# A change to a kernel

A Trainium2 kernel in raw Bass. Each change is traced through the code before it is run; then its result is given, and at the end why.

## The inputs

From the reference program:

~~~python
kernel_name = 'mk_macaron_d1_jaxref_r8_beb9ea'
_drawn_inputs = setup_inputs
def setup_inputs(seed: int=0):
    np.random.seed(seed)
    _w = jnp.asarray
    def _L0_attn_setup():
        import jax, jax.numpy as jnp
        import numpy as np
        D_MODEL = 128
        N_HEAD = 16
        HEAD_DIM = D_MODEL // N_HEAD
        EPS = 1e-06
        B, T = (4, 128)
        def _eml(x, agg, eps=EPS):
            return jnp.log(jnp.abs(x) + eps) - jnp.log(agg + eps)
        def _split_heads(t):
            b, s, _ = t.shape
            return t.reshape(b, s, N_HEAD, HEAD_DIM).transpose(0, 2, 1, 3)
        key = jax.random.key(seed)
        k0, k1, k2, k3 = jax.random.split(key, 4)
        x = jax.random.normal(k0, (B, T, D_MODEL), dtype=jnp.float32)
        bound = 0.1 / np.sqrt(D_MODEL)
        w_qkv = jax.random.uniform(k1, (3 * D_MODEL, D_MODEL), jnp.float32, -bound, bound)
        w_ky = jax.random.uniform(k2, (D_MODEL, D_MODEL), jnp.float32, -bound, bound)
        w_proj = jax.random.uniform(k3, (D_MODEL, D_MODEL), jnp.float32, -bound, bound)
        return {'x': x, 'w_qkv': w_qkv, 'w_ky': w_ky, 'w_proj': w_proj}
    _L0_attn_in = _L0_attn_setup()
    def _L0_ffn_setup():
        import jax, jax.numpy as jnp
        import numpy as np
        S, N, D, F, E = (256, 8, 128, 512, 8)
        STD = 0.02
        key = jax.random.key(seed)
        ks = jax.random.split(key, 5)
        x = jax.random.normal(ks[0], (S, N, D), dtype=jnp.float32)
        Wg = jax.random.normal(ks[1], (E, D), dtype=jnp.float32) * STD
        W1 = jax.random.normal(ks[2], (E, F, D), dtype=jnp.float32) * STD
        b1 = jnp.zeros((E, F), dtype=jnp.float32)
        W2 = jax.random.normal(ks[3], (E, D, F), dtype=jnp.float32) * STD
        b2 = jnp.zeros((E, D), dtype=jnp.float32)
        return {'x': x, 'Wg': Wg, 'W1': W1, 'b1': b1, 'W2': W2, 'b2': b2}
    _L0_ffn_in = _L0_ffn_setup()
    _d = {'L0_attn_x': _L0_attn_in['x'], 'L0_attn_w_qkv': _L0_attn_in['w_qkv'], 'L0_attn_w_ky': _L0_attn_in['w_ky'], 'L0_attn_w_proj': _L0_attn_in['w_proj'], 'L0_ffn_Wg': _L0_ffn_in['Wg'], 'L0_ffn_W1': _L0_ffn_in['W1'], 'L0_ffn_b1': _L0_ffn_in['b1'], 'L0_ffn_W2': _L0_ffn_in['W2'], 'L0_ffn_b2': _L0_ffn_in['b2']}
    _x0 = _d['L0_attn_x']
    _d['L0_attn_x'] = jax.random.normal(jax.random.fold_in(jax.random.key(seed), 1), (4, 512, 128), dtype=_x0.dtype)
    del _x0
    return _d
def setup_inputs(seed=0):
    import zlib
    import numpy as np
    out = dict(_drawn_inputs(seed))
    spreads = {'L0_ffn_b1': (0.0, 0.8), 'L0_ffn_b2': (0.0, 0.457)}
    factors = {'L0_attn_w_qkv': 8.0,
     'L0_attn_w_ky': 8.0,
     'L0_attn_w_proj': 8.0,
     'L0_ffn_Wg': 2.965,
     'L0_ffn_W1': 5.925,
     'L0_ffn_W2': 5.367}
    for name, (base, spread) in spreads.items():
        noise = np.random.default_rng([zlib.crc32(name.encode()), seed]).standard_normal(out[name].shape)
        drawn = base * np.exp(spread * noise) if base else spread * noise
        out[name] = jnp.asarray(drawn.astype(out[name].dtype))
    for name, factor in factors.items():
        out[name] = (out[name] * factor).astype(out[name].dtype)
    return out
~~~

## The kernel

This version passes the check below. Parts that the changes do not touch are left out, as marked.

~~~python
import numpy as np
import concourse.bass as bass
from concourse import mybir
from contextlib import ExitStack
P = 128
NT = 16
NB, TB = 4, 4
SEQ = TB * P
E, F = 8, 512
FC = F // P
W1_W = F + FC
RING = 4
NS = NT + E - 1
H, HD = 16, 8
HP = H // 2
TERMS = 3
# ... lines 17 to 19 left out
KROWS = HD * PRODUCTS
EXP_AND_LN = 6
EPS = 1e-6
LN_EPS = 1e-5
SCALE = float(1.0 / np.sqrt(HD))
CLIP = 15.0 / SCALE
MASKED = -3.0e4
STEPS = NB * HP
LAG = HP + 4
# ... lines 29 to 35 left out
QUAD = 32
PJ_BANK = 4
SLOTS = (slice(0, 2), slice(2, 4), slice(4, 6))
TWO_SLOTS = LAG
AV_BANK = 6
QV_BANK = 6
# ... lines 42 to 48 left out
R_AT = A_AT + 1
Q_AT = R_AT + 1
# ... lines 51 to 53 left out
T_AT = N_AT + 1
P_AT = T_AT + 1
X_AT = P_AT + 1
END_STEP = (NB - 1) * HP + X_AT + 2
LN_PARTS = ((0, 0, 2), (0, 2, 4), (1, 0, 1), (1, 1, 4), (2, 0, 3), (2, 3, 4))
PROJECTIONS = ((0, 0), (1, 0), (2, 0), (0, 1), (1, 1), (2, 1), (0, 2), (0, 3), (1, 2), (1, 3), (2, 2), (2, 3))
STACKS = ((0, 1), (1, 2), (2, 3), (3, 4), (4, 5), (5, 6), (6, 8), (8, 10), (10, 12))
# ... lines 61 to 70 stand in the diff
    return v - 3 if v % 2 == 1 and 0 <= v - 3 < STEPS else None
def fills_before(s):
    return 3 * min(s, STEPS) + 3 * max(0, min(s - LAG, STEPS))
def a_fill(s, g):
    return fills_before(s) + (2 * g + 1 if s >= LAG else g)
# ... lines 76 to 82 left out
def build(nc, x_in, wattn_in, wg_in, w1_in, w2_in, b2_in, out):
    f32, bf16, u32, i32 = mybir.dt.float32, mybir.dt.bfloat16, mybir.dt.uint32, mybir.dt.int32
    ALU, ACT, AX = mybir.AluOpType, mybir.ActivationFunctionType, mybir.AxisListType.X
    ds = bass.ds
    ctx = ExitStack()
    with ctx:
        def sb(name, shape, dt=f32):
            return ctx.enter_context(nc.sbuf_tensor(name, shape, dt))
        def sem(name):
            return ctx.enter_context(nc.semaphore(name))
        X = sb("X", [P, NT, P])
        R1 = sb("R1", [P, 8192])
        W1 = R1[:, 0:RING * W1_W].rearrange("p (r n) -> p r n", r=RING)
        W2 = R1[:, RING * W1_W:RING * W1_W + E * F]
        XN2 = R1[:, 0:2048].rearrange("p (n d) -> p n d", n=NT)
# ... lines 98 to 104 left out
        OT = R1[:, 7488:8000]
        QREM = OT
        stats = R1[:, 8000:8096].rearrange("p (n s) -> p n s", n=NT)
        mv = R1[:, 8096:8128].rearrange("p (n s) -> p n s", n=NT)
        lnt = R1[:, 8128:8192].rearrange("p (k n) -> p k n", k=4)
# ... lines 110 to 115 left out
        XS = R3[:, 0:NS * 2 * P].rearrange("p (s d) -> p s d", s=NS)
        YO = R3[:, 18048:18048 + NS * P].rearrange("p (s d) -> p s d", s=NS)
        TC = R3[:, 20992:20992 + NT * TERMS * NS // 2].bitcast(bf16)\
            .rearrange("p (n k s) -> p n k s", n=NT, k=TERMS)
        XN1 = R3[:, 5912:5912 + NT * P].rearrange("p (n d) -> p n d", n=NT)
        XNT1 = R3[:, 10496:12544]
        RH = R3[:, 22528:23552].bitcast(bf16).rearrange("p (n r) -> p n r", n=NT)
        TH = R3[:, 23552:23552 + NT * NS // 2].bitcast(bf16).rearrange("p (n s) -> p n s", n=NT)
        TI = R3[:, 23744:23744 + NT * NS].bitcast(bf16).rearrange("p (n k s) -> p n k s", n=NT, k=2)
        HT = R3[:, 8960:9984].rearrange("p (r n) -> p r n", r=2)
        B2 = R3[:, 12544:12544 + E * P]
        XT = R3[:, 14784:15808].rearrange("p (r n) -> p r n", r=2)
        T3 = R3[:, 16384:24576]
        sh = T3[:, 0:128].rearrange("p (n e) -> p n e", n=NT)
        ex = T3[:, 128:256].rearrange("p (n e) -> p n e", n=NT)
        cand = T3[:, 256:384].rearrange("p (n e) -> p n e", n=NT)
        posm = T3[:, 384:512].rearrange("p (n e) -> p n e", n=NT)
# ... lines 133 to 136 left out
        mx, cmin, ssum, posf = (T3[:, 896 + 16 * k:912 + 16 * k] for k in range(4))
        cnt, nt, bst, bend = (T3[:, 960 + 8 * k:968 + 8 * k] for k in range(4))
        mapf = T3[:, 1000:1000 + NS]
        oh = T3[:, 1024:1092].bitcast(bf16).rearrange("p (n e) -> p n e", n=NT + 1)
        full, rowno, first, tile = (T3[:, 1100 + 16 * k:1116 + 16 * k] for k in range(4))
        token, other = (T3[:, 1170 + 30 * k:1170 + 30 * k + NS] for k in range(2))
        source = T3[:, 1230:1230 + NS].bitcast(u32)
        fullm = T3[:, 1260:1516].rearrange("p (n j) -> p n j", n=NT)
        firstm = T3[:, 1520:1648].rearrange("p (n e) -> p n e", n=NT)
        QT = sb("QT", [P, NT, P])
        VF = sb("V", [P, NT * H * (HD + 1) + QUAD])
        V = VF[:, 0:NT * H * (HD + 1)].rearrange("p (n h c) -> p n h c", n=NT, h=H)
# ... lines 149 to 153 left out
        CL3 = sb("CL3", [P, 2, SEQ])
        CL = [CL3] + [R2[:, 1536 + a:1536 + a + 2 * n].rearrange("p (r n) -> p r n", r=2)
# ... lines 156 to 161 stand in the diff
        MA = sb("MA", [P, SEQ + P])
        MB = sb("MB", [P, 5 * P], i32)
        utri = sb("utri", [P, P], bf16)
        onesb = sb("onesb", [P, P], bf16)
        em8 = sb("em8", [P, E])
        rows = sb("rows", [P, P])
        number = sb("number", [P, 1])
        j128 = sb("j128", [P, NT])
        lower8 = sb("lower8", [P, E, E])
# ... lines 171 to 178 left out
        spare = sb("spare", [P, NS])
        dest = sb("dest", [P, NS], u32)
        emap = sb("emap", [P, NS], u32)
        PS = ctx.enter_context(nc.psum_tensor("PS", [P, 8, 512], f32))
        rows_d = nc.dram_tensor("rows_d", (NT * P, 2 * P), f32, kind="Internal").ap()
# ... lines 184 to 189 stand in the diff
        s_b = sem("biases_loaded")
        s_xb = sem("biased_rows_ready")
        s_row = sem("rows_in_tile_ready")
        s_rh = sem("row_onehot_ready")
        s_rhv = sem("row_onehot_of_dve_ready")
# ... lines 195 to 198 left out
        s_c0 = sem("const_fill")
        s_c = sem("consts_ready")
        s_dve = sem("dve_chain")
        s_var = sem("variance_ready")
        s_std = sem("std_ready")
        s_xn = sem("xn_ready")
        s_tp = sem("xnt_transposed")
        s_xnt = sem("xnt_copied")
        s_sc = sem("scores_ready")
        s_sh = sem("shifted_scores")
        s_ex = sem("exp_scores")
        s_oh = sem("onehot_ready")
        s_rk = sem("ranks_ready")
# ... lines 212 to 227 left out
        s_xr = sem("residual_ready")
# ... lines 229 to 235 left out
        s_qc = sem("q_copied")
        s_vc = sem("v_copied")
# ... lines 238 to 250 left out
        s_aot = sem("av_out_of_psum")
        s_aotp = sem("av_transposed")
        s_ao = sem("av_copied")
# ... lines 254 to 264 left out
        s_pr = sem("attn_projected")
# ... lines 266 to 273 left out
        def spread(a, axis, n):
            shape = list(a.shape)
            shape[axis] = n
            return a.broadcast_to(shape)
        def ckf(b):
            return ck[:, b % 2, :, :].rearrange("p i h -> p (i h)")
        block = ctx.enter_context(nc.Block())
        def rows_of(terms, term):
# ... lines 282 to 295 stand in the diff
                sp.dma_start(W1[:, k, :], w1_in[ds(e, 1), :, :].rearrange("o p n -> p (o n)"))\
                    .then_inc(s_w1[k], 16)
            def slots(r):
                sp.wait_ge(s_pos, r + 1)
                with sp.Fori(0, NS // RING - 1) as g:
# ... lines 301 to 305 left out
            def store_x(b):
                sp.dma_start(rows_d[b * SEQ:(b + 1) * SEQ, P:2 * P].rearrange("(n p) d -> p n d", p=P),
                             X[:, b * TB:(b + 1) * TB, :]).then_inc(s_xnd, 16)
            def store_xn(k, b):
                sp.wait_ge(s_xn, NT * k + TB * (b + 1))
                sp.dma_start(rows_d[b * SEQ:(b + 1) * SEQ, 0:P].rearrange("(n p) d -> p n d", p=P),
                             XN1[:, b * TB:(b + 1) * TB, :]).then_inc(s_xnd, 16)
            for b in range(NB):
                sp.wait_ge(s_x[b], 16)
# ... lines 315 to 320 stand in the diff
                sp.dma_start(X[:, b * TB:(b + 1) * TB, :],
                             x_d[b * SEQ:(b + 1) * SEQ, :].rearrange("(n p) d -> p n d", p=P))\
                    .then_inc(s_xg[b], 16)
            def stack(i, terms=(0, 1, 2)):
                m0, m1 = STACKS[i]
                which, b0 = PROJECTIONS[m0]
                dst = (QS, YS, KS)[which]
                for term in terms:
                    sp.wait_ge((s_hi, s_mid, s_lo)[term], m1)
# ... lines 330 to 333 left out
            def scaled_q_stack(b):
# ... lines 335 to 338 left out
                for term, ready in enumerate((s_qhi, s_qmid, s_qlo)):
                    sp.wait_ge(ready, b + 1)
# ... lines 341 to 349 left out
            for b in range(1, NB):
                scaled_q_stack(b)
            sp.wait_ge(s_pb, 6 * STEPS)
            sp.dma_start(B2, b2_in.rearrange("(o e) d -> o (e d)", o=1).broadcast_to([P, E * P])).then_inc(s_b, 16)
# ... lines 354 to 395 stand in the diff
                                   fill=MASKED, base=0, pattern=[[-1, P]], channel_multiplier=1)\
                    .then_inc(s_c, 1)
            for at in (0, P):
# ... lines 399 to 405 stand in the diff
                for n in range(n0, min(n1, POOL_ROWS[r])):
                    pool.tensor_scalar(RH[:, n, :], rows[:, :], rowno[:, n:n + 1], None,
                                       ALU.is_equal).then_inc(s_rh, 1)
            def gather(r):
                pool.wait_ge(s_src, r + 1)
                pool.wait_ge(s_xnd, 2 * 16 * NB * (r + 1))
# ... lines 412 to 423 left out
                        pool.indirect_dma_start(out, to, YO[:, s, :], None, bounds_check=NT * P - 1,
                                                oob_is_err=False).then_inc(s_out, 16)
# ... lines 426 to 431 stand in the diff
                pool.wait_ge(s_rem, m + 1)
                pool.tensor_copy(mid, REM[:, m % 2, :]).then_inc(s_mid, 1)
                pool.wait_ge(s_mid, m + 1)
                pool.tensor_tensor(lo, REM[:, m % 2, :], mid, ALU.subtract).then_inc(s_lo, 1)
# ... lines 436 to 438 left out
            def link(ins):
                done[0] += 1
                ins.then_inc(s_pool, 1)
                pool.wait_ge(s_pool, done[0])
            def agg_sums(b):
                pool.wait_ge(s_e, 2 * TB * HP * (b + 1))
# ... lines 445 to 515 left out
        def _(act):
# ... lines 517 to 520 left out
            def deviations(part):
                _, b0, b1 = LN_PARTS[part]
                act.wait_ge(s_var, part + 1)
                act.activation(lnt[:, 1, b0 * TB:b1 * TB], lnt[:, 0, b0 * TB:b1 * TB], ACT.Sqrt)\
                    .then_inc(s_std, 1)
# ... lines 526 to 533 stand in the diff
                    if c == 0 and (not isinstance(s, int) or s >= 2):
                        act.wait_ge(s_dn, s + (r * NS - 1))
                    last = act.activation(HT[:, k % 2, c * P:(c + 1) * P],
                                          PS[:, k % 2, c * P:(c + 1) * P], ACT.Gelu,
# ... lines 538 to 552 stand in the diff
                    for k in range(RING):
# ... lines 554 to 563 stand in the diff
                act.wait_ge(s_pj, m + 1)
# ... lines 565 to 567 left out
                act.activation(SP3[u][:, 0, c * SEQ:(c + 1) * SEQ], PS[:, PJ_BANK + c, :], ACT.Copy)\
# ... lines 569 to 628 left out
            for s in range(END_STEP):
# ... lines 630 to 638 left out
                if 0 <= v < STEPS:
                    logs(v, 0)
                if s < STEPS:
                    exponentials(s, 0)
                    exponentials(s, 1)
# ... lines 644 to 655 stand in the diff
            done = [0]
# ... lines 657 to 659 left out
            def settle():
                dve.wait_ge(s_dve, done[0])
            def link(ins):
                mark(ins)
                settle()
            def moments(b):
                for n in range(b * TB, (b + 1) * TB):
                    mark(dve.bn_stats(stats[:, n, :], X[:, n, :]))
# ... lines 668 to 685 stand in the diff
                    dve.tensor_scalar(xn[:, n, :], X[:, n, :], mv[:, n, 0:1], lnt[:, 2, n:n + 1],
                                      ALU.subtract, ALU.mult).then_inc(s_xn, 1)
            def layer_norm(part, xn):
                deviation(part)
                normal_rows(part, xn)
            def over_n(a, k=NT):
# ... lines 692 to 725 stand in the diff
                link(dve.reduce_sum(bst, bsm, axis=AX))
                link(dve.tensor_tensor(firstm, oh[:, 0:NT, :], over_n(bst), ALU.mult))
                link(dve.reduce_sum(first, firstm, axis=AX))
                link(dve.scalar_tensor_tensor(out=tile, in0=full, scalar=-1.0, in1=first,
                                              op0=ALU.add, op1=ALU.add))
                link(dve.tensor_tensor(TH, over_n(slot_no[:, :]), over_e(tile, NS), ALU.is_equal))
# ... lines 732 to 744 stand in the diff
                link(dve.scalar_tensor_tensor(out=other, in0=token, scalar=0.5, in1=spare[:, :],
                                              op0=ALU.is_lt, op1=ALU.mult))
                dve.scalar_tensor_tensor(out=dest[:, :], in0=token, scalar=-1.0, in1=other,
                                         op0=ALU.add, op1=ALU.add).then_inc(s_dest, 1)
                dve.wait_ge(s_ex, r + 1)
# ... lines 750 to 770 left out
            def add_bias(r, s):
# ... lines 772 to 777 left out
                dve.scalar_tensor_tensor(out=x, in0=B2[:, ds(e * P, P)], scalar=scoef[:, s:s + 1], in1=x,
                                         op0=ALU.mult, op1=ALU.add).then_inc(s_xb, 1)
            def slot_out(r, s):
                dve.wait_ge(s_xb, r * NS + s + 1)
                dve.wait_ge(s_dn, s + (r * NS + 1))
                dve.scalar_tensor_tensor(out=YO[:, s, :], in0=PS[:, s % 2 + 6, 0:P],
                                         scalar=scoef[:, s:s + 1], in1=XS[:, s, P:2 * P],
                                         op0=ALU.mult, op1=ALU.add).then_inc(s_y, 1)
            def constants():
# ... lines 787 to 793 stand in the diff
                for k in range(4):
# ... lines 795 to 797 left out
                dve.wait_ge(s_b, 16 * (r + 1))
# ... lines 799 to 804 left out
                        add_bias(r, s + 1)
# ... lines 806 to 817 stand in the diff
                dve.wait_ge(s_hi, m + 1)
                if m >= 2:
                    dve.wait_ge(s_lo, m - 1)
                dve.tensor_tensor(REM[:, c, :], PS[:, PJ_BANK + c, :], SP3[u][:, 0, c * SEQ:(c + 1) * SEQ],
                                  ALU.subtract).then_inc(s_rem, 1)
# ... lines 823 to 828 left out
            def last_term(m):
                u, c = m // 2, m % 2
                dve.wait_ge(s_mid, m + 1)
                dve.tensor_tensor(SP3[u][:, 2, c * SEQ:(c + 1) * SEQ], REM[:, c, :],
                                  SP3[u][:, 1, c * SEQ:(c + 1) * SEQ], ALU.subtract).then_inc(s_lo, 1)
# ... lines 834 to 837 left out
            deviation(3)
            for m in range(2):
                remainder(m)
            for m in range(2):
                last_term(m)
            normal_rows(3, XN2)
            remainder(2)
            for t in range(FIRST_ROWS):
                v_rows(t)
            def clip_scores(s, g):
                n = Y_N[g]
# ... lines 849 to 851 left out
                mask = MA[:, Y_MASK[g]:Y_MASK[g] + n].rearrange("p (o n) -> p o n", o=1)
# ... lines 853 to 893 left out
            def after(s):
# ... lines 895 to 899 left out
                for b in range(NB):
# ... lines 901 to 915 left out
                    if at == X_AT:
# ... lines 917 to 920 left out
                        dve.wait_ge(s_xr, b + 1)
# ... lines 922 to 924 left out
            for s in range(END_STEP):
# ... lines 926 to 928 left out
                for g in range(3):
                    if 0 <= v < STEPS:
                        abs_scores(v, g)
                    if g == 2 and leaving(v) is not None:
                        heads_out(leaving(v))
# ... lines 934 to 980 stand in the diff
                last.then_inc(s_ix, 1)
            def slot_coefficients(r):
                pe.wait_ge(s_tc, r + 1)
                for n in range(NT):
                    last = pe.matmul(PS[:, COEF_BANK, 0:TERMS * NS], RH[:, n, :], TC[:, n, :, :],
                                     start=n == 0, stop=n == NT - 1)
                last.then_inc(s_cf, 1)
            def first_transpose(r, s):
# ... lines 989 to 991 left out
                pe.transpose(PS[:, 4 + s % 2, 0:P], XS[:, s, 0:P], ident[:, :]).then_inc(s_px0, 1)
            def slot_transposes(r, g):
# ... lines 994 to 998 left out
                for s in range(4 * g, min(4 * g + 4, NS)):
                    last = pe.transpose(PS[:, 4 + g % 2, (s % 4) * P:(s % 4 + 1) * P], XS[:, s, 0:P],
# ... lines 1001 to 1016 left out
            def down(r, s):
# ... lines 1018 to 1021 left out
                for c in range(FC):
                    last = pe.matmul(PS[:, 6 + s % 2, 0:P], HT[:, s % 2, c * P:(c + 1) * P],
# ... lines 1024 to 1027 left out
            def ffn(r):
                slot_tokens(r)
                pe.wait_ge(s_pos, r + 1)
                for s in range(NS + 1):
# ... lines 1032 to 1037 left out
                    if s == 1:
                        slot_coefficients(r)
# ... lines 1040 to 1052 stand in the diff
                which, b = PROJECTIONS[m]
                if m >= 2:
# ... lines 1055 to 1058 left out
            def q_v_rows(t):
# ... lines 1060 to 1062 left out
                for k in range(2):
                    n = 2 * t + k
                    last = pe.matmul(PS[:, QV_BANK + t % 2, k * 2 * P:(k + 1) * 2 * P],
# ... lines 1066 to 1080 stand in the diff
                    pe.wait_ge(s_rem, 12)
                elif n >= 2:
                    pe.wait_ge(s_read, n - (1 if n < 3 * TWO_SLOTS else 2))
                    if n - 3 in HEADS_IN:
                        pe.wait_ge(s_ao, HEADS_IN[n - 3])
            def scores_a(s, g):
                b, hp, n = s // HP, s % HP, a_fill(s, g)
                slot_free(n)
                for i, at in Y_TILES[g]:
                    for par in range(2):
                        rows = slice(64 * par, 64 * par + KROWS)
                        last = pe.matmul(PS[:, SLOTS[slot(n)], :][:, par, at:at + (i + 1) * P],
# ... lines 1093 to 1110 left out
            def weigh(v, piece):
# ... lines 1112 to 1116 left out
                for u in (v, v + 1):
                    for par in range(2):
                        quad = QUAD * (2 * par + u % 2)
                        head = ((b * TB + j) * H + par * HP + u % HP) * (HD + 1)
                        last = pe.matmul(PS[quad:quad + QUAD, AV_BANK, j * P:SEQ],
# ... lines 1122 to 1124 left out
                last.then_inc(s_av, 1)
            def weighed_t(v):
                pe.wait_ge(s_aot, v // 2 + 1)
                slot_free(ao_fill(v + 3))
                used = ident[:, :].rearrange("p (q r) -> p q r", r=QUAD)[:, :, 0:HD + 1]
                for i in range(TB):
                    at = AO_COL + i * 4 * (HD + 1)
                    last = pe.matmul(PS[:, 2 * slot(ao_fill(v + 3)), at:at + 4 * (HD + 1)],
                                     AOT[:, i * P:(i + 1) * P], used, start=True, stop=True)
                last.then_inc(s_aotp, 1)
            def v_prefix(b, shift):
                if shift == 0:
                    if b + 1 < NB:
# ... lines 1138 to 1143 stand in the diff
                if shift == TB - 1:
                    last.then_inc(s_cv, 1)
            def after(s):
# ... lines 1147 to 1153 left out
                for b in range(NB):
                    at = s - b * HP
                    if at == Q_AT:
# ... lines 1157 to 1159 left out
                        for i in range(TB):
                            last = pe.transpose(PS[:, 7, i * P:(i + 1) * P], QT[:, b * TB + i, :],
# ... lines 1162 to 1175 left out
            for s in range(END_STEP):
# ... lines 1177 to 1183 left out
                for g in range(3):
# ... lines 1185 to 1200 left out
                    if g == (1 if s < STEPS else 2) and leaving(v + 1) is not None:
                        weigh(leaving(v + 1), 1)
                    if s % HP == C_AT % HP and 0 <= s - C_AT < STEPS:
# ... lines 1204 to 1218 stand in the diff
           L0_ffn_W2, L0_ffn_b2):
    import concourse.bacc as bacc
# ... lines 1221 to 1246 left out
~~~

## The check

Each version is built for the chip and then run in the instruction-level simulator with its race detector on. The run must end, and the outputs must be finite and agree with the reference within bounds. A version can fail by a data race, a semaphore race, a deadlock, NaN or inf, wrong values, a read of memory that it has not written, or a refusal by the build. The simulator fills memory that was never written with NaN and refuses most reads of bytes that still belong to an earlier tile. The race detector takes semaphore waits and drains, with what follows from them, as order. Queue order serves between TensorE's matmuls and transposes, except in the row-tile case below; on another engine it does not order a compute instruction's write after an earlier compute instruction's read, whatever the distance. It also counts as data races, when nothing orders them, two engines on one PSUM bank and 32-partition quadrant, reads included; two matmuls from different row tiles of one tiling mode into one bank and quadrant; and two Pool instructions in which different Q7 cores both read or both write the same 16 partitions, the cores being counted from each operand's start partition. A wait on an engine's compute instruction covers its earlier compute instructions. Most reads of SBUF or PSUM bytes last written under another tensor's name are refused, padding included.

## Change 1, to the kernel above

~~~diff
--- before.py
+++ after.py
@@ -61,10 +61,11 @@
 FIRST_PROJECTIONS = 3
 FIRST_ROWS = 2
 LN_EARLY = (NB - 1) * HP + N_AT
-TURN_EARLY = (NB - 1) * HP + P_AT
+TURN_AT = ((NB - 1) * HP + Q_AT + 8, (NB - 1) * HP + Q_AT + 9, STEPS + LAG - 1, (NB - 1) * HP + X_AT)
 ROUTE_TILES = (((0, 8), (8, 16)), ((0, 12), (12, 16)))
-SCORE_BANKS, RANK_BANKS, INDEX_BANK, COEF_BANK = (2, 3), (4, 5), 2, 3
-POOL_ROWS = (12, 8)
+SCORE_BANKS, RANK_BANKS, INDEX_BANK, COEF_BANK = ((2, 3), (3, 2)), ((4, 5), (5, 4)), 2, 3
+POOL_ROWS = (12, NT)
+TURN_BANK = ((0, 1, 0, 1), (0, 1, 0, 1), (7, 7, 0, 1))
 def part_no(r, i):
     return r * len(ROUTE_TILES[0]) + i + 1
 def leaving(v):
@@ -156,6 +157,8 @@
                       for a, n in ((0, 4 * P), (8 * P, 2 * P))]
         WA = sb("WA", [P, 5, P])
         WG = sb("WG", [P, E])
+        WC = sb("WC", [P, E])
+        shift = sb("shift", [P, NT])
         ident = sb("ident", [P, P])
         tri = sb("tri", [P, P])
         ones = sb("ones", [P, P])
@@ -184,6 +187,10 @@
         x_d = nc.dram_tensor("x_d", (NT * P + NS * P, P), f32, kind="Internal").ap()
         s_x = [sem(f"x_{b}_loaded") for b in range(NB)]
         s_wg = sem("gate_weights_loaded")
+        s_ws = sem("gate_weights_summed")
+        s_wc = sem("gate_weights_centred")
+        s_nb = sem("norm_scale_and_shift_ready")
+        s_shr = sem("shifted_scores_scaled")
         s_wa = sem("attn_weights_loaded")
         s_w1 = [sem(f"w1_ring_{k}_loaded") for k in range(RING)]
         s_w2 = sem("w2_loaded")
@@ -282,14 +289,11 @@
             return [t for t in range(len(terms)) if terms[t] == term]
         @block.sync
         def _(sp):
+            sp.dma_start(WG[:, :], wg_in).then_inc(s_wg, 16)
             for b in range(NB):
                 sp.dma_start(X[:, b * TB:(b + 1) * TB, :],
                              x_in[b * SEQ:(b + 1) * SEQ, :].rearrange("(n p) d -> p n d", p=P))\
                     .then_inc(s_x[b], 16)
-            sp.dma_start(WG[:, :], wg_in).then_inc(s_wg, 16)
-            sp.dma_start(B2, b2_in.rearrange("(o e) d -> o (e d)", o=1).broadcast_to([P, E * P])).then_inc(s_b, 16)
-            sp.dma_start(W2, w2_in).then_inc(s_w2, 16)
-            sp.dma_start(WA[:, :, :], wattn_in).then_inc(s_wa, 16)
             def load_w1(r, s, k):
                 e = sp.value_load(emap[0:1, ds(s, 1)], min_val=0, max_val=E - 1)
                 sp.wait_ge(s_h, s + (r * NS - RING + 1))
@@ -315,6 +319,8 @@
                 store_x(b)
             for b in range(NB):
                 store_xn(0, b)
+            sp.dma_start(B2, b2_in.rearrange("(o e) d -> o (e d)", o=1).broadcast_to([P, E * P])).then_inc(s_b, 16)
+            sp.dma_start(WA[:, :, :], wattn_in).then_inc(s_wa, 16)
             slots(0)
             sp.wait_ge(s_xd, 16 * NS)
             for b in range(NB):
@@ -354,42 +360,46 @@
             for b in range(NB - 1):
                 sp.wait_ge(s_xr, b + 1)
                 store_x(b)
-            for b in range(NB - 1):
+            sp.wait_ge(s_aotp, STEPS // 2)
+            sp.dma_start(W2, w2_in).then_inc(s_w2, 16)
+            for b in range(NB - 2):
                 store_xn(2, b)
-            sp.wait_ge(s_pr, NB)
-            sp.dma_start(W2, w2_in).then_inc(s_w2, 16)
             sp.wait_ge(s_xr, NB)
             store_x(NB - 1)
-            store_xn(2, NB - 1)
+            for b in range(NB - 2, NB):
+                store_xn(2, b)
             slots(1)
             sp.wait_ge(s_out, 16 * NS)
         @block.gpsimd
         def _(pool):
             pool.memset(ident[:, :], 0.0).then_inc(s_c0, 1)
-            pool.memset(tri[:, :], 1.0).then_inc(s_c0, 1)
             pool.memset(ones[:, :], 1.0).then_inc(s_c0, 1)
-            pool.memset(utri[:, :], 1.0).then_inc(s_c0, 1)
-            pool.memset(onesb[:, :], 1.0).then_inc(s_c0, 1)
-            pool.memset(MA[:, :], CLIP).then_inc(s_c0, 1)
-            pool.memset(MB[:, :], -1).then_inc(s_c0, 1)
-            pool.memset(VF[:, :], 1.0).then_inc(s_c0, 1)
+            pool.wait_ge(s_c0, 2)
+            pool.affine_select(out=ident[:, :], in_=ident[:, :], compare_op=ALU.not_equal, fill=1.0,
+                               base=0, pattern=[[-1, P]], channel_multiplier=1).then_inc(s_c, 1)
             ok = dict(allow_small_or_imprecise_dtypes=True)
             pool.iota(em8[:, :], [[1, E]], base=-E, channel_multiplier=0, **ok).then_inc(s_c0, 1)
+            pool.memset(onesb[:, :], 1.0).then_inc(s_c0, 1)
+            pool.memset(utri[:, :], 1.0).then_inc(s_c0, 1)
+            pool.wait_ge(s_c0, 5)
+            pool.affine_select(out=utri[:, :], in_=utri[:, :], compare_op=ALU.is_gt, fill=0.0,
+                               base=0, pattern=[[1, P]], channel_multiplier=-1).then_inc(s_c, 1)
+            pool.iota(j128[:, :], [[P, NT]], base=0, channel_multiplier=0, **ok).then_inc(s_c0, 1)
             pool.iota(rows[:, :], [[1, P]], base=-P, channel_multiplier=0, **ok).then_inc(s_c0, 1)
-            pool.iota(number[:, :], [[1, 1]], base=1, channel_multiplier=1, **ok).then_inc(s_c0, 1)
-            pool.iota(j128[:, :], [[P, NT]], base=0, channel_multiplier=0, **ok).then_inc(s_c0, 1)
             pool.iota(lower8[:, :, :], [[1, E], [-1, E]], base=0, channel_multiplier=0, **ok)\
                 .then_inc(s_c0, 1)
             pool.iota(slot_no[:, :], [[1, NS]], base=0, channel_multiplier=0, **ok).then_inc(s_c0, 1)
+            pool.iota(number[:, :], [[1, 1]], base=1, channel_multiplier=1, **ok).then_inc(s_c0, 1)
             pool.iota(spare[:, :], [[P, NS]], base=NT * P + 1, channel_multiplier=1, **ok)\
                 .then_inc(s_c0, 1)
+            pool.wait_ge(s_c0, 11)
+            pool.tensor_scalar(lower8[:, :, :], lower8[:, :, :], 0.0, None, ALU.is_gt).then_inc(s_c, 1)
             pool.iota(seen[:, :], [[P, TB]], base=1, channel_multiplier=1, **ok).then_inc(s_c0, 1)
-            pool.wait_ge(s_c0, 16)
-            pool.affine_select(out=ident[:, :], in_=ident[:, :], compare_op=ALU.not_equal, fill=1.0,
-                               base=0, pattern=[[-1, P]], channel_multiplier=1).then_inc(s_c, 1)
+            pool.memset(tri[:, :], 1.0).then_inc(s_c0, 1)
+            pool.memset(MA[:, :], CLIP).then_inc(s_c0, 1)
+            pool.memset(MB[:, :], -1).then_inc(s_c0, 1)
+            pool.wait_ge(s_c0, 15)
             pool.affine_select(out=tri[:, :], in_=tri[:, :], compare_op=ALU.is_ge, fill=0.0,
-                               base=0, pattern=[[1, P]], channel_multiplier=-1).then_inc(s_c, 1)
-            pool.affine_select(out=utri[:, :], in_=utri[:, :], compare_op=ALU.is_gt, fill=0.0,
                                base=0, pattern=[[1, P]], channel_multiplier=-1).then_inc(s_c, 1)
             for at in (SEQ - P, SEQ):
                 pool.affine_select(out=MA[:, at:at + P], in_=MA[:, at:at + P], compare_op=ALU.is_ge,
@@ -399,7 +409,6 @@
                 pool.affine_select(out=MB[:, at:at + P], in_=MB[:, at:at + P], compare_op=ALU.is_ge,
                                    fill=0, base=0, pattern=[[1, P]], channel_multiplier=-1)\
                     .then_inc(s_c, 1)
-            pool.tensor_scalar(lower8[:, :, :], lower8[:, :, :], 0.0, None, ALU.is_gt).then_inc(s_c, 1)
             def row_onehots(r, i):
                 n0, n1 = ROUTE_TILES[r][i]
                 pool.wait_ge(s_row, part_no(r, i))
@@ -426,6 +435,7 @@
             for i in range(len(ROUTE_TILES[0])):
                 row_onehots(0, i)
             gather(0)
+            pool.memset(VF[:, :], 1.0).then_inc(s_c, 1)
             scatter_back(0)
             def last_terms(m):
                 mid, lo = (SP3[m // 2][:, term, m % 2 * SEQ:(m % 2 + 1) * SEQ] for term in (1, 2))
@@ -526,8 +536,13 @@
             def copy_xnt(k, b0, b1, xnt):
                 for g in range(b0, b1):
                     act.wait_ge(s_tp, NB * k + g + 1)
-                    act.activation(xnt[:, g * SEQ:(g + 1) * SEQ], PS[:, g % 2, :], ACT.Copy)\
+                    act.activation(xnt[:, g * SEQ:(g + 1) * SEQ], PS[:, TURN_BANK[k][g], :], ACT.Copy)\
                         .then_inc(s_xnt, 1)
+            def normal_rows(n0, n1, norms):
+                act.wait_ge(s_nb, norms)
+                for n in range(n0, n1):
+                    act.activation(XN1[:, n, :], X[:, n, :], ACT.Identity, bias=shift[:, n:n + 1],
+                                   scale=lnt[:, 2, n:n + 1]).then_inc(s_xn, 1)
             def gelu(r, s, k):
                 act.wait_ge(s_up, s + (r * NS + 1))
                 for c in range(FC):
@@ -538,15 +553,13 @@
                                           bias=W1[:, k, F + c:F + c + 1])
                 last.then_inc(s_h, 1)
             def ffn(r):
-                act.wait_ge(s_sh, part_no(r, len(ROUTE_TILES[r]) - 1))
-                act.activation(ex, sh, ACT.Exp).then_inc(s_ex, 1)
                 act.wait_ge(s_pos, r + 1)
-                if r:
-                    act.wait_ge(s_pr, NB)
                 for k in range(RING):
                     e = act.value_load(emap[0:1, k:k + 1], min_val=0, max_val=E - 1)
                     act.dma_start(W1[:, k, :], w1_in[ds(e, 1), :, :].rearrange("o p n -> p (o n)"))\
                         .then_inc(s_w1[k], 16)
+                act.wait_ge(s_shr, r + 1)
+                act.activation(ex, sh, ACT.Exp).then_inc(s_ex, 1)
                 for k in range(RING):
                     gelu(r, k, k)
                 with act.Fori(1, NS // RING) as g:
@@ -554,10 +567,15 @@
                         gelu(r, g * RING + k, k)
                 for s in range(NS // RING * RING, NS):
                     gelu(r, s, s % RING)
+            copy_xnt(0, 0, 2, XNT1)
+            act.dma_start(W2, w2_in).then_inc(s_w2, 16)
             deviations(0)
-            copy_xnt(0, 0, 1, XNT1)
+            copy_xnt(0, 2, 3, XNT1)
+            normal_rows(0, 4, 1)
+            copy_xnt(0, 3, 4, XNT1)
+            normal_rows(4, 8, 1)
             deviations(1)
-            copy_xnt(0, 1, 4, XNT1)
+            normal_rows(8, 16, 2)
             ffn(0)
             def first_term(m):
                 u, c = m // 2, m % 2
@@ -644,12 +662,19 @@
                 if s < LAG - 1:
                     exponentials(s, 2)
                 after(s)
+                for b in range(2):
+                    if s == TURN_AT[b]:
+                        copy_xnt(2, b, b + 1, XNT1)
+                if s == TURN_AT[2] + 1:
+                    copy_xnt(2, 2, 3, XNT1)
                 if s == LN_EARLY:
                     deviations(4)
-                if s == TURN_EARLY + 1:
-                    copy_xnt(2, 0, 3, XNT1)
+                if s == LN_EARLY + 2:
+                    normal_rows(0, 8, 3)
+            copy_xnt(2, 3, 4, XNT1)
             deviations(5)
-            copy_xnt(2, 3, 4, XNT1)
+            normal_rows(8, 12, 3)
+            normal_rows(12, 16, 4)
             ffn(1)
         @block.vector
         def _(dve):
@@ -668,18 +693,26 @@
                 settle()
                 for n in range(b * TB, (b + 1) * TB):
                     mark(dve.bn_aggr(mv[:, n, :], stats[:, n, :]))
-            def deviation(part):
+            def variance(part):
                 _, b0, b1 = LN_PARTS[part]
+                settle()
+                dve.tensor_scalar(lnt[:, 0, b0 * TB:b1 * TB], mv[:, b0 * TB:b1 * TB, 1], LN_EPS, None, ALU.add)\
+                    .then_inc(s_var, 1)
+            def inverse(part):
+                k, b0, b1 = LN_PARTS[part]
                 var, std, inv, tmp = (lnt[:, j, b0 * TB:b1 * TB] for j in range(4))
-                settle()
-                dve.tensor_scalar(var, mv[:, b0 * TB:b1 * TB, 1], LN_EPS, None, ALU.add)\
-                    .then_inc(s_var, 1)
                 dve.wait_ge(s_std, part + 1)
                 link(dve.reciprocal(inv, std))
                 link(dve.tensor_tensor(tmp, inv, inv, ALU.mult))
                 link(dve.tensor_tensor(tmp, tmp, var, ALU.mult))
                 link(dve.tensor_scalar(tmp, tmp, -0.5, 1.5, ALU.mult, ALU.add))
                 link(dve.tensor_tensor(inv, inv, tmp, ALU.mult))
+                if k != 1:
+                    dve.scalar_tensor_tensor(out=shift[:, b0 * TB:b1 * TB], in0=mv[:, b0 * TB:b1 * TB, 0],
+                                             scalar=-1.0, in1=inv, op0=ALU.mult, op1=ALU.mult).then_inc(s_nb, 1)
+            def deviation(part):
+                variance(part)
+                inverse(part)
             def normal_rows(part, xn):
                 _, b0, b1 = LN_PARTS[part]
                 for n in range(b0 * TB, b1 * TB):
@@ -692,34 +725,44 @@
                 return spread(a.rearrange("p (o e) -> p o e", o=1), 1, k)
             def over_e(a, k=E):
                 return spread(a.rearrange("p (n o) -> p n o", o=1), 2, k)
-            def route(r, i):
+            def centre():
+                dve.wait_ge(s_ws, 1)
+                dve.scalar_tensor_tensor(out=WC[:, :], in0=PS[:, 6, 0:E], scalar=-1.0 / P, in1=WG[:, :],
+                                         op0=ALU.mult, op1=ALU.add).then_inc(s_wc, 1)
+            def of_part(bank, n0, n1):
+                return PS[:, bank, n0 * E:n1 * E].rearrange("p (n e) -> p n e", n=n1 - n0)
+            def route_scores(r, i):
                 n0, n1 = ROUTE_TILES[r][i]
                 n, part = n1 - n0, part_no(r, i)
-                oh_, sh_, cand_, posm_, fullm_ = (a[:, n0:n1, :] for a in (oh, sh, cand, posm, fullm))
-                mx_, cmin_, posf_, full_ = (a[:, n0:n1] for a in (mx, cmin, posf, full))
-                def of_part(bank):
-                    return PS[:, bank, n0 * E:n1 * E].rearrange("p (n e) -> p n e", n=n)
+                oh_, sh_, cand_ = (a[:, n0:n1, :] for a in (oh, sh, cand))
+                mx_, cmin_ = (a[:, n0:n1] for a in (mx, cmin))
+                scores = of_part(SCORE_BANKS[r][i], n0, n1)
                 if i == 0:
                     link(dve.memset(oh[:, NT, :], 0.0))
                 dve.wait_ge(s_sc, part)
-                link(dve.reduce_max(mx_, of_part(SCORE_BANKS[i]), axis=AX))
-                dve.tensor_tensor(sh_, of_part(SCORE_BANKS[i]), over_e(mx_), ALU.subtract).then_inc(s_sh, 1)
+                link(dve.reduce_max(mx_, scores, axis=AX))
+                dve.tensor_tensor(sh_, scores, over_e(mx_), ALU.subtract).then_inc(s_sh, 1)
                 dve.wait_ge(s_sh, part)
-                dve.wait_ge(s_c, 8)
+                dve.wait_ge(s_c, 3)
                 link(dve.scalar_tensor_tensor(out=cand_, in0=sh_, scalar=0.0, in1=over_n(em8[:, :], n),
                                               op0=ALU.is_ge, op1=ALU.mult))
                 link(dve.tensor_reduce(cmin_, cand_, axis=AX, op=ALU.min))
                 dve.tensor_tensor(oh_, over_n(em8[:, :], n), over_e(cmin_), ALU.is_equal)\
                     .then_inc(s_oh, 1)
-                dve.wait_ge(s_rk, part)
-                link(dve.tensor_tensor(posm_, of_part(RANK_BANKS[i]), oh_, ALU.mult))
+            def route_ranks(r, i):
+                n0, n1 = ROUTE_TILES[r][i]
+                n = n1 - n0
+                oh_, posm_, fullm_ = (a[:, n0:n1, :] for a in (oh, posm, fullm))
+                posf_, full_ = (a[:, n0:n1] for a in (posf, full))
+                dve.wait_ge(s_rk, part_no(r, i))
+                link(dve.tensor_tensor(posm_, of_part(RANK_BANKS[r][i], n0, n1), oh_, ALU.mult))
                 link(dve.reduce_sum(posf_, posm_, axis=AX))
                 link(dve.tensor_tensor(fullm_, over_e(posf_, NT), over_n(j128[:, :], n), ALU.is_ge))
                 link(dve.reduce_sum(full_, fullm_, axis=AX))
                 dve.scalar_tensor_tensor(out=rowno[:, n0:n1], in0=full_, scalar=float(-P), in1=posf_,
                                          op0=ALU.mult, op1=ALU.add).then_inc(s_row, 1)
             def slot_map(r):
-                link(dve.tensor_copy(cnt, PS[:, RANK_BANKS[len(ROUTE_TILES[r]) - 1], NT * E:NT * E + E]))
+                link(dve.tensor_copy(cnt, PS[:, RANK_BANKS[r][-1], NT * E:NT * E + E]))
                 link(dve.tensor_tensor(ntc, over_e(cnt, NT), over_n(j128[:, :], E), ALU.is_gt))
                 link(dve.reduce_sum(nt, ntc, axis=AX))
                 link(dve.tensor_tensor(bsm, over_n(nt, E), lower8[:, :, :], ALU.mult))
@@ -732,13 +775,15 @@
                 link(dve.tensor_scalar(TI[:, :, 0, :], TH, number[:, 0:1], None, ALU.mult))
                 dve.tensor_tensor(TI[:, :, 1, :], TH, over_e(j128[:, :], NS), ALU.mult).then_inc(s_ti, 1)
                 n0 = POOL_ROWS[r]
-                dve.wait_ge(s_row, part_no(r, len(ROUTE_TILES[r]) - 1))
-                dve.tensor_tensor(RH[:, n0:NT, :], over_n(rows[:, :], NT - n0),
-                                  over_e(rowno[:, n0:NT], P), ALU.is_equal).then_inc(s_rhv, 1)
+                if n0 < NT:
+                    dve.wait_ge(s_row, part_no(r, len(ROUTE_TILES[r]) - 1))
+                    dve.tensor_tensor(RH[:, n0:NT, :], over_n(rows[:, :], NT - n0),
+                                      over_e(rowno[:, n0:NT], P), ALU.is_equal).then_inc(s_rhv, 1)
                 link(dve.tensor_tensor(bend, bst, nt, ALU.add))
                 link(dve.tensor_tensor(mapm, over_e(slot_no[:, :]), over_n(bend, NS), ALU.is_ge))
                 link(dve.reduce_sum(mapf, mapm, axis=AX))
                 dve.tensor_scalar(emap[:, :], mapf, float(E - 1), None, ALU.min).then_inc(s_pos, 1)
+                dve.tensor_tensor(sh, sh, over_e(lnt[:, 2, :]), ALU.mult).then_inc(s_shr, 1)
                 dve.wait_ge(s_ix, r + 1)
                 link(dve.reduce_sum(token, PS[:, INDEX_BANK, 0:2 * NS].rearrange("p (k s) -> p s k", k=2), axis=AX))
                 dve.tensor_scalar(source, token, -1.0, 0.0, ALU.add, ALU.max).then_inc(s_src, 1)
@@ -787,7 +832,6 @@
                 dve.wait_ge(s_c, 8)
                 link(dve.tensor_scalar(MB[:, :], MB[:, :], 1, None, ALU.logical_shift_right))
             def ffn(r):
-                route(r, len(ROUTE_TILES[r]) - 1)
                 slot_map(r)
                 if r == 0:
                     constants()
@@ -806,12 +850,20 @@
             def reloaded(b):
                 dve.wait_ge(s_xg[b], 16)
                 moments(b)
-            for part in range(2):
-                for b in (2 * part, 2 * part + 1):
-                    dve.wait_ge(s_x[b], 16)
-                    moments(b)
-                layer_norm(part, XN1)
-            route(0, 0)
+            def loaded(b):
+                dve.wait_ge(s_x[b], 16)
+                moments(b)
+            centre()
+            loaded(0)
+            loaded(1)
+            deviation(0)
+            route_scores(0, 0)
+            loaded(2)
+            route_ranks(0, 0)
+            loaded(3)
+            route_scores(0, 1)
+            deviation(1)
+            route_ranks(0, 1)
             ffn(0)
             def remainder(m):
                 u, c = m // 2, m % 2
@@ -934,47 +986,59 @@
                     if s < STEPS:
                         clip_scores(s, g)
                 after(s)
+                if s == LN_EARLY - 1:
+                    variance(4)
                 if s == LN_EARLY:
-                    layer_norm(4, XN1)
-            layer_norm(5, XN1)
-            route(1, 0)
+                    route_scores(1, 0)
+                    inverse(4)
+                if s == LN_EARLY + 2:
+                    route_ranks(1, 0)
+            variance(5)
+            route_scores(1, 1)
+            inverse(5)
+            route_ranks(1, 1)
             ffn(1)
         @block.tensor
         def _(pe):
-            def layer_norm(part, xn):
-                k, b0, b1 = LN_PARTS[part]
-                for g in range(b0, b1):
-                    pe.wait_ge(s_xn, NT * k + TB * (g + 1))
-                    if g >= 2:
-                        pe.wait_ge(s_xnt, NB * k + g - 1)
-                    for j in range(TB):
-                        last = pe.transpose(PS[:, g % 2, j * P:(j + 1) * P], xn[:, g * TB + j, :],
-                                            ident[:, :])
-                    last.then_inc(s_tp, 1)
+            def turn(k, g):
+                if k == 0:
+                    pe.wait_ge(s_x[g], 16)
+                if k == 2:
+                    pe.wait_ge(s_xr, g + 1)
+                if g >= 2 and k < 2:
+                    pe.wait_ge(s_xnt, NB * k + g - 1)
+                for j in range(TB):
+                    n = g * TB + j
+                    if k == 1:
+                        pe.wait_ge(s_xn, NT + n + 1)
+                    last = pe.transpose(PS[:, TURN_BANK[k][g], j * P:(j + 1) * P],
+                                        (XN2 if k == 1 else X)[:, n, :], ident[:, :])
+                last.then_inc(s_tp, 1)
             def gate(r, i, n0, n1):
                 for n in range(n0, n1):
                     if n % TB == 0:
                         pe.wait_ge(s_xnt, 2 * NB * r + n // TB + 1)
-                    last = pe.matmul(PS[:, SCORE_BANKS[i], n * E:(n + 1) * E], XNT1[:, n * P:(n + 1) * P],
-                                     WG[:, :], start=True, stop=True)
+                    last = pe.matmul(PS[:, SCORE_BANKS[r][i], n * E:(n + 1) * E], XNT1[:, n * P:(n + 1) * P],
+                                     WC[:, :], start=True, stop=True)
                 if n1 == ROUTE_TILES[r][i][1]:
                     last.then_inc(s_sc, 1)
             def ranks(r, i):
                 n0, n1 = ROUTE_TILES[r][i]
                 end = n1 + (n1 == NT)
                 pe.wait_ge(s_oh, part_no(r, i))
-                pe.matmul(PS[:, RANK_BANKS[i], n0 * E:end * E], utri[:, :], oh[:, n0:end, :],
+                pe.matmul(PS[:, RANK_BANKS[r][i], n0 * E:end * E], utri[:, :], oh[:, n0:end, :],
                           start=True, stop=False)
                 for n in range(end - 1):
                     first = max(n + 1, n0)
-                    last = pe.matmul(PS[:, RANK_BANKS[i], first * E:end * E], onesb[:, :],
+                    last = pe.matmul(PS[:, RANK_BANKS[r][i], first * E:end * E], onesb[:, :],
                                      spread(oh[:, n:n + 1, :], 1, end - first), start=False,
                                      stop=n == end - 2)
                 last.then_inc(s_rk, 1)
             def slot_tokens(r):
                 pe.wait_ge(s_ti, r + 1)
                 pe.wait_ge(s_rh, sum(POOL_ROWS[:r + 1]))
-                pe.wait_ge(s_rhv, r + 1)
+                if r == 0:
+                    pe.wait_ge(s_rhv, 1)
                 for n in range(NT):
                     last = pe.matmul(PS[:, INDEX_BANK, 0:2 * NS], RH[:, n, :], TI[:, n, :, :],
                                      start=n == 0, stop=n == NT - 1)
@@ -1040,13 +1104,20 @@
                         pe.wait_ge(s_w2, 16 * (r + 1))
                     if s >= 1:
                         down(r, s - 1)
-            pe.wait_ge(s_c, 8)
+            pe.wait_ge(s_c, 1)
             pe.wait_ge(s_wg, 16)
-            layer_norm(0, XN1)
-            gate(0, 0, *ROUTE_TILES[0][0])
-            layer_norm(1, XN1)
+            pe.matmul(PS[:, 6, 0:E], ones[:, :], WG[:, :], start=True, stop=True).then_inc(s_ws, 1)
+            turn(0, 0)
+            turn(0, 1)
+            pe.wait_ge(s_wc, 1)
+            gate(0, 0, 0, 4)
+            turn(0, 2)
+            gate(0, 0, 4, 8)
+            turn(0, 3)
+            gate(0, 1, 8, 12)
+            pe.wait_ge(s_c, 2)
             ranks(0, 0)
-            gate(0, 1, *ROUTE_TILES[0][1])
+            gate(0, 1, 12, 16)
             ranks(0, 1)
             ffn(0)
             def project(m):
@@ -1066,15 +1137,17 @@
                                      XNT2[:, n * P:(n + 1) * P], WA[:, 0:2, :], start=True, stop=True)
                 last.then_inc(s_qv, 1)
             pe.wait_ge(s_wa, 16)
-            layer_norm(2, XN2)
+            turn(1, 0)
             pe.wait_ge(s_xnt, NB + 1)
             for m in range(2):
                 project(m)
             for t in range(FIRST_ROWS):
                 q_v_rows(t)
             project(2)
-            layer_norm(3, XN2)
+            for b in range(1, NB):
+                turn(1, b)
             pe.wait_ge(s_xnt, 2 * NB)
+            pe.wait_ge(s_c, 9)
             def slot_free(n):
                 if n == 3 * TWO_SLOTS:
                     pe.wait_ge(s_hi, 12)
@@ -1138,6 +1211,8 @@
                         pe.wait_ge(s_qrem, b + 2)
                     if b:
                         pe.wait_ge(s_xr, b)
+                    if b == NB - 1:
+                        pe.wait_ge(s_xnt, 2 * NB + 2)
                 last = pe.matmul(PS[:, 7, shift * P:SEQ], (ones if shift else tri)[:, :],
                                  V[:, b * TB:(b + 1) * TB - shift, :, 0:HD], start=shift == 0,
                                  stop=shift == TB - 1)
@@ -1204,15 +1279,24 @@
                         for k in ((0,), (1,), (2, 3))[g]:
                             v_prefix((s - C_AT) // HP, k)
                 after(s)
-                if s == TURN_EARLY:
+                if s == TURN_AT[0]:
+                    pe.wait_ge(s_xr, NB - 1)
+                    turn(2, 0)
+                if s == TURN_AT[1]:
+                    pe.wait_ge(s_xnt, 2 * NB + 1)
+                    turn(2, 1)
+                if s == TURN_AT[2]:
+                    slot_free(fills_before(END_STEP) + 1)
+                    turn(2, 2)
+                if s == LN_EARLY:
                     pe.wait_ge(s_read, fills_before(END_STEP))
-                    pe.wait_ge(s_ao, STEPS)
-                    pe.wait_ge(s_aot, STEPS // 2)
-                    layer_norm(4, XN1)
-            gate(1, 0, *ROUTE_TILES[1][0])
-            layer_norm(5, XN1)
+                    gate(1, 0, *ROUTE_TILES[1][0])
+                if s == LN_EARLY + 1:
+                    ranks(1, 0)
+            pe.wait_ge(s_ao, STEPS)
+            pe.wait_ge(s_aot, STEPS // 2)
+            turn(2, 3)
             gate(1, 1, *ROUTE_TILES[1][1])
-            ranks(1, 0)
             ranks(1, 1)
             ffn(1)
 def kernel(L0_attn_x, L0_attn_w_qkv, L0_attn_w_ky, L0_attn_w_proj, L0_ffn_Wg, L0_ffn_W1, L0_ffn_b1,
~~~

### Trace

**Step 1. Hunks in order.**
- Constants: `TURN_AT`, per-round `SCORE_BANKS` ((2,3),(3,2)), `RANK_BANKS` ((4,5),(5,4)), `POOL_ROWS=(12,NT)`, `TURN_BANK`.
- New SBUF `WC`, `shift`; new semaphores `s_ws`, `s_wc`, `s_nb`, `s_shr`.
- SP: `WG` first; `B2`, `WA` after `store_xn(0,b)`; the first `W2` load goes to ACT, the second waits for `s_aotp` 16.
- Pool: constants reordered, `VF` memset after `gather(0)` as a ninth `s_c`.
- ACT: `copy_xnt` by `TURN_BANK`; `normal_rows` writes `XN1`; Exp waits for `s_shr`; the `s_pr` wait is gone.
- DVE: `variance`/`inverse` split, `shift`, `centre`, `route` split, `sh` scaled in `slot_map`, `RH` part conditional.
- PE: `turn` on `X`, gate with `WC`, phase 2 turns inside the step loop, `s_c` waits changed.

**Step 2. Is the arithmetic the same?** `ones` times `WG` gives each column sum in bank 6. `scalar=-1.0 / P` plus `WG` gives w minus its mean, so x·WC equals (x−mean)·w. The positive factor inv is missing, which leaves the argmax alone. `sh` is multiplied by `lnt[:, 2, :]` before Exp, restoring the softmax. For `XN1`, ACT computes x·inv + shift with shift = mv·(−1)·inv, which is the normal row. Bias and scale are [P,1] operands, legal on ScalarE. Values agree up to rounding.

**Step 3. Pool counts.** `s_c0`: ident 1, ones 2 (wait 2); em8 3, onesb 4, utri 5 (wait 5); j128 6, rows 7, lower8 8, slot_no 9, number 10, spare 11 (wait 11); seen 12, tri 13, MA 14, MB 15 (wait 15). All four match. `s_c`: ident 1, utri 2, lower8 3, tri 4, MA 5 and 6, MB 7 and 8, VF 9. PE at `s_c` 1 has ident and ones; at 2 utri and onesb. DVE at 3 has em8, j128, slot_no and lower8. `constants()` at 8 still covers MA and MB.

**Step 4. Start-up, by hand.** PE: column sums, turn 0 into bank 0, turn 1 into bank 1, wait `s_wc`, gate tiles 0..3 in bank 2. Turn 2 waits for `s_xnt` 1, turn 3 for 2; those are the copies out of banks 0 and 1. ACT: copies 0 and 1, `W2`, `deviations(0)` on `s_var` 1, copy 2, rows on `s_nb` 1. DVE reaches `s_var` after `centre` and two loads, and `inverse(0)` before waiting for `s_sc`. `gate(0,0,4,8)` needs copy 1; `gate(0,1,8,12)` needs copy 2, which sits behind `deviations(0)` only. `ranks(0,0)` then serves `route_ranks(0,0)`. No cycle. `deviations(1)` waits for `variance(1)`, which follows `route_scores(0,1)`; that needs copy 3, earlier on ACT. Closed.

**Step 5. Do same-engine hazards open?** `shift` is not linked, but its readers wait for `s_nb`. Its read of `mv` is followed by a phase 1 write of `mv` only after `s_xn`, SP stores, FFN and `s_xg`. The `sh` multiply follows linked readers; `lnt` is rewritten only after DVE's `s_ex` wait, which follows ACT's `s_shr` wait. `oh` is read in `route_ranks` behind `s_rk`, behind `s_oh`.

**Step 6. Shared counters.** `s_xn`: ACT 16, DVE 16, ACT 16. DVE's share begins after stores and reload; ACT's last share waits for `s_nb` 3 from DVE. `s_nb` gives 1, 2 for parts 0, 1 and 3, 4 for parts 4, 5. Part 4 covers tiles 0..11 and ACT uses 3 for exactly those. `s_rh`: 12, then 12+16=28, and `sum(POOL_ROWS[:2])` is 28; `s_rhv` is asked for only in round 0. `s_w2` reaches 16 and 32.

**Step 7. Can SBUF be overwritten early?** `W1` prefetch in round 1 waits for `s_pos` 2; DVE gets there after `s_xr` 4, which follows the projection, so the dropped `s_pr` is implied. The early `W2` load covers R1 2064..6159. `OT` at 7488 is outside; the other aliases are in left-out lines. `s_aotp` 16 covers all `AOT` reads. XNT1, XN1 and T3 share R3 with attention data whose definitions are left out too; no conflict can be shown.

**Step 8. PSUM in phase 2.** Fills total 192. After the two-slot period, fill 36 waits for projection banks 4 and 5, so the evident rotation puts fill 190 in banks 0 and 1. `slot_free(193)` waits for `s_read` 191, meaning fill 190 is read. That frees bank 0 for turn 2 and later bank 1 for turn 3. Heads land in even banks, `2 * slot(...)`. Gate part 0 uses bank 3 and ranks part 0 bank 5, odd ones; banks 2 and 4 wait for `s_ao` 32. Whether the last heads' slot is slot 0 depends on `ao_fill`, left out.

**Step 9. Bank 7.** Turn 0 waits for `s_xr` 3, so the last projection before it has been read. Turn 1 waits for `s_xnt` 9, and `v_prefix(3)` for 10. The last would hang if it were issued before turn 1; `C_AT` is left out. `v_prefix(b)` already waits for the Q of batch b+1, putting it at or past step 8b+Q_AT+8. The turns stand at Q_AT+8 and +9 on the batch 3 scale, a slot evidently fitted to that gap.

**Step 10. Step-loop cycle?** DVE `variance(4)` at LN_EARLY−1, ACT `deviations(4)` at LN_EARLY, PE gate at LN_EARLY needing copies 9..11, ranks one step later, DVE ranks one after that. Each waits backward provided LN_EARLY is past step 44; `N_AT` is left out.

**Step 11. VF memset.** `V` needs the 1.0 column and DVE overwrites the rest in `v_rows`. PE waits for `s_c` 9 before scores, but after the first two `v_rows` groups. Is memset → `v_rows` ordered? Pool issues `scatter_back(0)` after the memset, and DVE's phase 1 depends on those DMAs. Issue is not completion, so this alone is weak. `last_terms` in the Pool queue raises `s_mid`, and DVE's `last_term(0)` waits for `s_mid` before `v_rows`; that orders it if Pool makes those terms. The engine making terms 0 and 1 is left out. This is the riskiest place.

**Step 12. Weighing.** Counts, banks and shared semaphores close where printed. The remaining risks are the VF ordering, then bank 7 placement, then R3 aliases, none shown to fail. The riskiest new access is the late `VF` memset; `dve.wait_ge(s_mid, m + 1)` probably closes it for DVE and `pe.wait_ge(s_c, 9)` closes it for PE. The forecast is a pass, with a data race as the likeliest alternative.

Verdict before the run: it passes the check (chance of passing: 68 in 100).

### Result

The version failed with a data race.

~~~text
RaceCondition: Single-core race (core 0)
WRITE(V) without proper synchronization with prior op WRITE(V) which is Pool instruction #64, but this WRITE is only synchronized with Pool instructions through #40.
Prior Instruction I-651 :  PL Memset out=[dt.float32@V_set:[[2336, 128], [1, 2336]]] mode=Const constant=1065353216  update:S[consts_ready]++1
Current Instruction I-2915 : DVE TensorCopy wait:S[q_copied]>=1 out=[dt.float32@V_set:[[2336, 128], [9, 16], [1, 8]]] in=[dt.float32@PS_set+3200:[[4096, 128], [1, 128]]]  update:S[v_copied]++1
~~~

## Trying a fix

Step 11 found this fault. Pool #64 is the moved `VF` memset; DVE I-2915 is a `V` copy synchronized with Pool only through #40. The `s_mid` wait evidently gives no cover. DVE needs `s_c` at 9 before its first `v_rows`, where PE's later wait cannot help.

~~~diff
--- before.py
+++ after.py
@@ -895,4 +895,5 @@
             normal_rows(3, XN2)
             remainder(2)
+            dve.wait_ge(s_c, 9)
             for t in range(FIRST_ROWS):
                 v_rows(t)
~~~

The ninth `s_c` increment is the memset's own, so the wait orders every later DVE write to `V` behind it. Pool issues the memset before `scatter_back(0)`, on which the reload ahead of phase 1 depends, so no deadlock should arise. PE already waits for 9 before scores. What remains is a second fault hidden so far: bank 7, the dropped `s_pr` wait, or an R1 or R3 alias at the early turns. Chance of passing: 68 in 100.

The patched version passed the check.

The run confirms that one DVE wait on `s_c` at 9 orders the first `v_rows` copies behind the `VF` memset, and that none of the forecast's hidden faults appeared; the patched version was not run on a chip. It cures the fault: the count is raised by the memset itself. The memset keeps its later place, so no part of the change is given up.

## Why change 1 failed

The deciding rule is the check's: queue order on one engine says nothing about another, so a write after another engine's write needs a wait, direct or inherited, that reaches the first write. Before the change the memset was among the sixteen fills that `pool.wait_ge(s_c0, 16)` counted, ahead of every `s_c` increment, so `dve.wait_ge(s_c, 8)` covered it.

On a chip a late memset would put 1.0 over V rows. A whole FFN lies between, so that is unlikely in time (not run), but DVE has no printed wait for the memset's count before its first `v_rows`, and the Trainium skill's "GPSIMD Engine Reference" says that a core starts the next Pool instruction as soon as it finishes its share, while other cores may still be writing.

The trace in hindsight. Step 11 found the right pair and asked the right question, then left it open on "if Pool makes those terms", and step 12 turned that into "probably closes it". The printed code points to the answer. Pool's `last_terms(m)` raises both `s_mid` and `s_lo`, while DVE calls `last_term(m)` for `m in range(2)` and raises `s_lo` itself. If Pool also ran terms 0 and 1, `s_lo` would be raised twice per term against thresholds such as `dve.wait_ge(s_lo, m - 1)`. So Pool does not make them, and `s_mid` carries no Pool order to the first `v_rows`. The calls of `last_terms` are left out, so this is inferred; the message agrees with it, since the DVE copy is synchronized with Pool only through #40 and the memset is #64.

Step 3 had already set out DVE's waits on `s_c`, 3 and 8, against the memset's 9, which was the finding. Step 12's remark that `pe.wait_ge(s_c, 9)` closes PE is true for reads of `V`, but does nothing for DVE's earlier writes.

The bank 7 and R3 doubts stand equally in the patched version, which met no such fault in its run.

To carry over. When a one-time fill is moved later and given a higher count, list every engine that writes or reads the buffer and find on each a wait, direct or inherited, that orders its first access after the fill; a wait for the new count is one such wait, and a wait for the old count is not. Before crediting a semaphore with the order, establish which engine raises that particular count.
